# Finer signalling of expert results in the last pairs of blocks, and a new order for the final loads and stores

A Trainium2 kernel in raw Bass, reviewed for correctness before it was run.

## The reference

~~~python
import numpy as np
import jax
import jax.numpy as jnp
def _softmax(x, axis=-1):
    return jax.nn.softmax(x, axis=axis)
def _gelu(x):
    return jax.nn.gelu(x, approximate=True)
def _silu(x):
    return jax.nn.silu(x)
def _sigmoid(x):
    return jax.nn.sigmoid(x)
def _layernorm(x, axis=-1, eps=1e-05):
    m = jnp.mean(x, axis=axis, keepdims=True)
    v = jnp.var(x, axis=axis, keepdims=True)
    return (x - m) / jnp.sqrt(v + eps)
def _scatter_add(tgt, idx, src, axis=0):
    return tgt.at[idx].add(src)
def _segment_sum(src, seg, n):
    return jax.ops.segment_sum(src, seg, n)
kernel_name = 'mk_seq_postln_d1_jaxref_r4_feef26'
def setup_inputs(seed: int=0):
    np.random.seed(seed)
    _w = jnp.asarray
    def _L0_attn_setup():
        import jax, jax.numpy as jnp
        import numpy as np
        B, N, C = (8, 1024, 256)
        key = jax.random.key(seed)
        k1, k2, k3 = jax.random.split(key, 3)
        x = jax.random.normal(k1, (B, N, C), dtype=jnp.float32)
        w_qkv = jax.random.normal(k2, (3 * C, C), dtype=jnp.float32) * C ** (-0.5)
        w_conv1 = jax.random.normal(k3, (C,), dtype=jnp.float32) * C ** (-0.5)
        return {'x': x, 'w_qkv': w_qkv, 'w_conv1': w_conv1}
    _L0_attn_in = _L0_attn_setup()
    def _L0_ffn_setup():
        import jax, jax.numpy as jnp
        import numpy as np
        D = 256
        H = 192
        E = 8
        K = 2
        NS = 2
        ROUTE_SCALE = 1.0
        def _gated_mlp(x, w1, w2):
            h = x @ w1.T
            y, g = jnp.split(h, 2, axis=-1)
            return y * jax.nn.silu(g) @ w2.T
        key = jax.random.key(seed)
        ks = jax.random.split(key, 6)
        s = 0.02
        return {'x': jax.random.normal(ks[0], (2, 256, D), jnp.float32), 'gate_w': jax.random.normal(ks[1], (E, D), jnp.float32) * s, 'W1': jax.random.normal(ks[2], (E, 2 * H, D), jnp.float32) * s, 'W2': jax.random.normal(ks[3], (E, D, H), jnp.float32) * s, 'Ws1': jax.random.normal(ks[4], (2 * NS * H, D), jnp.float32) * s, 'Ws2': jax.random.normal(ks[5], (D, NS * H), jnp.float32) * s}
    _L0_ffn_in = _L0_ffn_setup()
    _d = {'L0_attn_x': _L0_attn_in['x'], 'L0_attn_w_qkv': _L0_attn_in['w_qkv'], 'L0_attn_w_conv1': _L0_attn_in['w_conv1'], 'L0_ffn_gate_w': _L0_ffn_in['gate_w'], 'L0_ffn_W1': _L0_ffn_in['W1'], 'L0_ffn_W2': _L0_ffn_in['W2'], 'L0_ffn_Ws1': _L0_ffn_in['Ws1'], 'L0_ffn_Ws2': _L0_ffn_in['Ws2']}
    _x0 = _d['L0_attn_x']
    _d['L0_attn_x'] = jax.random.normal(jax.random.fold_in(jax.random.key(seed), 1), (2, 2048, 256), dtype=_x0.dtype)
    del _x0
    return _d
def reference(L0_attn_x, L0_attn_w_qkv, L0_attn_w_conv1, L0_ffn_gate_w, L0_ffn_W1, L0_ffn_W2, L0_ffn_Ws1, L0_ffn_Ws2):
    def _L0_attn_ref(x, w_qkv, w_conv1):
        import jax, jax.numpy as jnp
        import numpy as np
        B, N, C = (8, 1024, 256)
        b, n, c = x.shape
        scale = c ** (-0.5)
        qkv = jnp.einsum('bnc,dc->bnd', x, w_qkv)
        q = qkv[..., :c]
        k = qkv[..., c:2 * c]
        v = qkv[..., 2 * c:]
        agent = jnp.einsum('bnc,c->bn', q, w_conv1)
        agent_attn = jax.nn.softmax(jnp.einsum('bn,bnc->bc', agent * scale, k), axis=-1)
        agent_v = jax.nn.softmax(jnp.einsum('bc,bnc->bn', agent_attn, v), axis=-1)
        agent_v = jnp.einsum('bn,bnc->bc', agent_v, v)
        agent_tok = jax.nn.softmax(agent[:, :, None], axis=-1)
        return agent_tok * agent_v[:, None, :]
    def _L0_ffn_ref(x, gate_w, W1, W2, Ws1, Ws2):
        import jax, jax.numpy as jnp
        import numpy as np
        D = 256
        H = 192
        E = 8
        K = 2
        NS = 2
        ROUTE_SCALE = 1.0
        def _gated_mlp(x, w1, w2):
            h = x @ w1.T
            y, g = jnp.split(h, 2, axis=-1)
            return y * jax.nn.silu(g) @ w2.T
        x_shape = x.shape
        xf = x.reshape(-1, D)
        T = xf.shape[0]
        scores = jax.nn.softmax((xf @ gate_w.T).astype(jnp.float32), axis=-1)
        top_vals, top_idx = jax.lax.top_k(scores, K)
        weights = (top_vals * ROUTE_SCALE).astype(x.dtype)
        w_dense = jnp.zeros((T, E), x.dtype).at[jnp.arange(T)[:, None], top_idx].set(weights)
        h = jnp.einsum('td,ehd->teh', xf, W1)
        y, g = jnp.split(h, 2, axis=-1)
        eo = jnp.einsum('teh,edh->ted', y * jax.nn.silu(g), W2)
        z = jnp.einsum('te,ted->td', w_dense, eo)
        z = z + _gated_mlp(xf, Ws1, Ws2)
        return z.reshape(x_shape)
    x = L0_attn_x
    x = _layernorm(x + _L0_attn_ref(x, L0_attn_w_qkv, L0_attn_w_conv1), axis=-1)
    x = _layernorm(x + _L0_ffn_ref(x, L0_ffn_gate_w, L0_ffn_W1, L0_ffn_W2, L0_ffn_Ws1, L0_ffn_Ws2), axis=-1)
    return x
_drawn_inputs = setup_inputs
def setup_inputs(seed=0):
    import zlib
    import numpy as np
    out = dict(_drawn_inputs(seed))
    spreads = {}
    factors = {'L0_ffn_gate_w': 8.0,
     'L0_ffn_W1': 8.0,
     'L0_ffn_W2': 8.0,
     'L0_ffn_Ws1': 2.875,
     'L0_ffn_Ws2': 2.794}
    for name, (base, spread) in spreads.items():
        noise = np.random.default_rng([zlib.crc32(name.encode()), seed]).standard_normal(out[name].shape)
        drawn = base * np.exp(spread * noise) if base else spread * noise
        out[name] = jnp.asarray(drawn.astype(out[name].dtype))
    for name, factor in factors.items():
        out[name] = (out[name] * factor).astype(out[name].dtype)
    return out
~~~

## The kernel before

This version passed the check below.

Parts that the change does not touch are left out, as marked.

~~~python
from contextlib import ExitStack
import numpy as np
import concourse.bass as bass
import concourse.mybir as mybir
F32 = mybir.dt.float32
F32R = mybir.dt.float32r
I32 = mybir.dt.int32
BF16 = mybir.dt.bfloat16
ALU = mybir.AluOpType
ACT = mybir.ActivationFunctionType
AX = mybir.AxisListType
RMAX = bass.bass_isa.ReduceOp.max
RADD = bass.bass_isa.ReduceOp.add
P = 128
B, N, C = 2, 2048, 256
TB = N // P
NT = B * TB
KC = C // P
E, K, H = 8, 2, 192
F = 2 * H
HS = 384
MC = HS // P
G = 4
GT = G * P
NG = NT // G
NP = NG // 2
EPS = 1e-5
NEAREST = 1.5 * 2.0 ** 23
SCALE = float(C) ** -0.5
CAP = B * N + P
BLOCKS = (K * B * N + E * (P - 1)) // P
NBK = -(-BLOCKS // 4) * 4
PAIRS = NBK // 2
IDLE = NBK - K * B * N // P
ROWS = E * CAP + IDLE * P
CX = C + 2 + E
DUMMY = K * B * N
OUTS = DUMMY + NBK * P
HR = H - P
RING = 1536
FULL = 16
FULL_AFTER = 3
PHASES = NG - FULL_AFTER + 3
SEGS = PHASES * E
HIDDEN = 2
HALF = NG - 0.5
assert FULL * P <= K * FULL_AFTER * GT - E * (P - 1) and FULL % 4 == 0
def closed_pairs(groups):
    return -(-((K * int(groups * GT) + E * (P - 1)) // P) // 2)
def width(j):
    return 2 if 2 * j + 1 < BLOCKS else 1
def stored(n, pairs):
    return 16 * sum(width(j) for j in range(n, pairs, 4))
def loaded(j):
    return 16 * sum(width(i) for i in range(j % 4, j + 1, 4))
def post_norm_layer(nc, x, w_qkv, w_kv_t, w_conv, gate_t, w1_t, w2_t, ws1_t, ws2_t, out):
    rows_in = nc.dram_tensor("rows_in", [ROWS, CX], F32, kind="Internal").ap()
    rows_out = nc.dram_tensor("rows_out", [OUTS, C], F32, kind="Internal").ap()
    with ExitStack() as ctx:
        def sb(name, shape, dt=F32):
            return ctx.enter_context(nc.sbuf_tensor(name, shape, dt))
        def sem(name):
            return ctx.enter_context(nc.semaphore(name))
        def pair(name):
            return [sem(f"{name}_even"), sem(f"{name}_odd")]
        xs = sb("xs", [P, NT, C])
        w1hi, w1lo = (sb(f"w1{n}", [P, E, KC, F], F32R) for n in ("hi", "lo"))
        w2hi, w2lo = (sb(f"w2{n}", [P, E, C], F32R) for n in ("hi", "lo"))
        w2rhi, w2rlo = (sb(f"w2r{n}", [P, E, C], F32R) for n in ("hi", "lo"))
        ws1hi, ws1lo = (sb(f"ws1{n}", [P, KC, 2 * HS], F32R) for n in ("hi", "lo"))
        ws2hi, ws2lo = (sb(f"ws2{n}", [P, MC, C], F32R) for n in ("hi", "lo"))
        x2 = [sb(f"x2_{n}", [P, G, CX]) for n in range(2)]
        xthi, xtlo = (sb(f"xt{n}", [P, KC, GT], F32R) for n in ("hi", "lo"))
        hthi, htlo = (sb(f"ht{n}", [P, MC, GT], F32R) for n in ("hi", "lo"))
        mix = sb("mix", [P, 4, GT])
        stage = sb("stage", [P, 2, 3072])
        ones = sb("ones", [P, P])
        ident = sb("ident", [P, P])
        gatef = sb("gatef", [P, KC, E])
        gate = sb("gate", [P, KC, 2, E], F32R)
        wcol = sb("wcol", [P, KC])
        epst = sb("epst", [P, 1])
        tok = sb("tok", [P, B, TB])
        tok2 = sb("tok2", [P, B, TB])
# ... lines 85 to 147 left out
        bank = ctx.enter_context(nc.psum_tensor("bank", [P, 8, 512], F32))
# ... lines 149 to 180 left out
        def last_results(n, k):
            tiles = slice(2 * (n % 2), 2 * (n % 2) + 2)
            return x2[k][:, tiles, 0:C] if n < 2 else spare_mix[:, k, tiles]
        tokf = tok[:].rearrange("p b t -> p (b t)")
        bank_x, bank_h = banks[0:2], [bank[:, 2 + 2 * n:4 + 2 * n] for n in range(2)]
# ... lines 186 to 218 left out
        s_bhp, s_bhhi, s_bht = sem("expert_ht_psum"), sem("expert_ht_hi"), sem("expert_ht")
        s_by, s_byev = sem("expert_out"), sem("expert_row")
        s_st = [sem(f"rows_stored{n}") for n in range(4)]
        s_below, s_tanh, s_weight = sem("logits_below"), sem("tanh"), sem("row_weights")
        s_soft = [sem(f"row_{n}") for n in ("denominators", "reciprocals", "exps", "sums", "shares", "seconds")]
        s_got = [sem(f"results_added{q}") for q in range(NG - 2)]
        s_last_in = [[sem(f"last_results{n}_{k}") for k in range(K)] for n in range(4)]
        s_last_x = [sem(f"last_added{k}") for k in range(K)]
        s_bst, s_var, s_std = sem("ln2_sums"), sem("ln2_stats"), sem("ln2_std")
# ... lines 228 to 234 left out
        DVE = ["g_row", "g", "max", "rcp", "col", "lmax", "mrow", "neg", "prcp", "s_row", "s"]
        PE = ["g", "g_spread", "logits", "col", "r", "lmax_t", "lmax_b", "psum", "s_spread", "value"]
        SCALAR = ["exp", "p"]
        def dve(name):
            return 1 + DVE.index(name)
        def pe_at(name):
            return 1 + PE.index(name)
        def act_at(name):
            return 1 + SCALAR.index(name)
        LN_AHEAD = 2
        EARLY = 10
        DOTS = ([("agent", 0, t) for t in range(TB)] + [("agent", 1, t) for t in range(EARLY)]
                + [("logit", 0, t) for t in range(TB)] + [("agent", 1, t) for t in range(EARLY, TB)]
                + [("logit", 1, t) for t in range(TB)])
        def dot_at(kind, b, t):
            return 1 + DOTS.index((kind, b, t))
        token_bank, max_bank, sum_bank = (banks[5], banks[3]), (banks[6], banks[3]), (banks[7], banks[3])
        NEWTONS = [(0, 2 * G), (2 * G, 4 * G), (4 * G, 6 * G), (6 * G, 7 * G), (7 * G, NT)]
        MEASURED = {19: (0, 0), 20: (0, 1), 21: (1, 0), 22: (1, 1), 24: (2, 0), 25: (2, 1), 27: (3, 0), 28: (3, 1),
                    31: (4, 0), 32: (4, 1), 36: (5, 0)}
        SCALED = {24: 0, 30: 1}
        FINISHED = {25: (0, 0), 26: (0, 1), 27: (1, 0), 28: (1, 1), 31: (2, 0), 32: (2, 1), 33: (3, 0)}
        STATS = [(q, h) for q in range(NG) for h in range(2)]
        def newton_of(t):
            return [n for n, (first, last) in enumerate(NEWTONS) if first <= t < last][0]
        def stat_at(q, h):
            return 1 + STATS.index((q, h))
        SPANS = [slice(0, FULL), slice(FULL, NBK)]
        def spread(n, k):
            at, size = n * F, SPANS[n].stop - SPANS[n].start
            return banks[3][:, at + k * size:at + (k + 1) * size]
        def hidden(g, m):
            return MC * g + m
        def buf(g, m):
            return hidden(g, m) % 2
        def result_bank(j):
            return bank_last if j == PAIRS - 1 else bank_y
        def pairs(step):
            for j in range(PAIRS + 2):
                step(j, lambda d, j=j: j + d if 0 <= j + d < PAIRS else None)
        def parts(s1, s2, a, b, r):
            return ([s1[:].rearrange("p k f -> p (k f)"), s2[:].rearrange("p m c -> p (m c)")]
                    + [a[:, 2 * n:2 * n + 2].rearrange("p e k f -> p (e k f)") for n in range(4)]
                    + [w[:, 4 * n:4 * n + 4].rearrange("p e c -> p (e c)") for w in (b, r) for n in range(2)])
        HI = parts(ws1hi, ws2hi, w1hi, w2hi, w2rhi)
        LO = parts(ws1lo, ws2lo, w1lo, w2lo, w2rlo)
        PIECES = len(HI)
        DMAS = [1, 1, 2, 2, 2, 2, 1, 1, 2, 2]
        RAW = [ring[n % 3][:, 0:HI[n].shape[1]] for n in range(PIECES)]
        @block.sync
        def _(sp):
# ... lines 286 to 323 left out
            def load_rows(j):
                if j >= 4:
                    sp.wait_ge(s_bxp, j - 3)
                    sp.wait_ge(s_to, (j - 4) // 2 + 1)
                for b in range(2 * j, 2 * j + width(j)):
                    r = sp.value_load(brow[0:1, b:b + 1], min_val=0, max_val=ROWS - P)
                    sp.dma_start(xq[j // 2 % 2][:, b % 4], rows_in[bass.ds(r, P), :]).then_inc(s_ld[j % 4], 16)
# ... lines 331 to 337 left out
            share_of = E // (FULL // 2 - 4)
            for j in range(4, FULL // 2):
                load_rows(j)
                for e in range((j - 4) * share_of, (j - 3) * share_of):
                    r = sp.value_load(zrow[0:1, e:e + 1], min_val=0, max_val=ROWS - P)
                    sp.dma_start(rows_in[bass.ds(r, P), :], clear[:]).then_inc(s_pad, 16)
            for n in range(2):
                sp.wait_ge(s_sc[n], 16 * K * G * NP)
            sp.wait_ge(s_pad, 16 * (IDLE + E))
            sp.wait_ge(s_tbl, 2)
            for j in range(FULL // 2, PAIRS):
                load_rows(j)
            results = rows_out[0:DUMMY].rearrange("(k b p j) c -> k b p j c", k=K, b=B, p=P)
            def load_last(n, closed):
                at = TB - 2 * G + 2 * n
                for m in range(4):
                    sp.wait_ge(s_st[m], stored(m, closed))
                for k in range(K):
                    sp.dma_start(last_results(n, k), results[k, B - 1][:, at:at + 2]).then_inc(s_last_in[n][k], 16)
            def store(t, tiles):
                b, j = t // TB, t % TB
                sp.dma_start(out[b].rearrange("(p j) c -> p j c", j=TB)[:, j:j + tiles, :],
                             xs[:, t:t + tiles, :]).then_inc(s_out, 16)
            def store_groups(groups):
                for q in groups:
                    sp.wait_ge(s_fin, 2 * q + 2)
                    store(q * G, G)
            store_groups(range(3))
            for u in range(2):
                sp.wait_ge(s_zev[u], NG)
            for n in range(2):
                load_last(n, closed_pairs(NG - 1))
            load_last(2, closed_pairs(HALF))
            load_last(3, PAIRS)
            store_groups([3, 4, 5, 6])
            sp.wait_ge(s_fin, 2 * NG - 1)
            sp.wait_ge(s_last, 1)
            store(NT - G, 2)
            sp.wait_ge(s_last, 2)
            store(NT - 2, 2)
            sp.wait_ge(s_out, 16 * (NG + 1))
        @block.gpsimd
        def _(pool):
            pool.memset(ones[:], 1.0).then_inc(s_mem, 1)
            pool.memset(ident[:], 0.0)
            pool.memset(epst[:], EPS / 4)
            pool.memset(padded, 0.0).then_inc(s_zero, 1)
            pool.memset(chosen[:], 0.0)
            pool.memset(onesb[:], 1.0)
            pool.memset(half[:], -0.5)
            pool.memset(tri, 1.0)
            pool.memset(clear[:, 0:C], 0.0)
            pool.memset(clear[:, C:CX], float(OUTS)).then_inc(s_mem, 1)
            pool.wait_ge(s_mem, 2)
            pool.affine_select(out=ident[:], in_=ident[:], compare_op=ALU.not_equal, fill=1.0, base=0,
                               pattern=[[-1, P]], channel_multiplier=1)
            pool.affine_select(out=tri, in_=tri, compare_op=ALU.is_gt, fill=0.0, base=0,
                               pattern=[[1, P]], channel_multiplier=-1).then_inc(s_mem, 1)
            pool.wait_ge(s_mem, 3)
            pool.tensor_copy(trib[:], tri)
            pool.iota(begin[:], [[CAP, E]], base=0, channel_multiplier=0, allow_small_or_imprecise_dtypes=True)
            pool.iota(ebase[:], [[CAP, E]], base=0, channel_multiplier=0, allow_small_or_imprecise_dtypes=True)
            pool.iota(eota[:], [[1, E]], base=0, channel_multiplier=0, allow_small_or_imprecise_dtypes=True)
            pool.iota(eblock[:], [[CAP // P, E]], base=0, channel_multiplier=0, allow_small_or_imprecise_dtypes=True)
            pool.iota(jcol[:], [[0, 1]], base=0, channel_multiplier=1, allow_small_or_imprecise_dtypes=True)
            pool.iota(token[:], [[N, B], [1, TB]], base=0, channel_multiplier=TB,
                      allow_small_or_imprecise_dtypes=True)
# ... lines 405 to 412 left out
            def low(n):
                pool.wait_ge(s_whi, n + 1)
                size = HI[n].shape[1]
                width = size if n < 6 else 2 * P
                for at in (slice(c, c + width) for c in range(0, size, width)):
                    ins = pool.tensor_tensor(LO[n][:, at], RAW[n][:, at], HI[n][:, at].bitcast(F32), ALU.subtract)
                ins.then_inc(s_wlo, 1)
            def token_shift(b):
                pool.wait_ge(s_dot, dot_at("agent", b, TB - 1))
# ... lines 422 to 449 left out
                for t in range(G):
                    if t == 2 and 0 < q < NG - 2:
                        rough_rstd(q + 2)
                    for k in range(K):
                        pool.indirect_dma_start(
                            rows_in[0:E * CAP, :], bass.IndirectOffsetOnAxis(slot[:, q * G + t, k:k + 1], 0),
                            x2[q % 2][:, t, :], None).then_inc(s_sc[q % 2], 16)
                if q == 0:
                    rough_rstd(2)
                elif q < 5:
                    low(5 + q)
            results = rows_out[0:DUMMY].rearrange("(k b p j) c -> k b p j c", k=K, b=B, p=P)
            def add_results(q, k):
                if k:
                    pool.wait_ge(s_got[q], 16)
                pool.dma_start(xs[:, q * G:(q + 1) * G, :], results[k, q * G // TB][:, q * G % TB:q * G % TB + G],
                               accum_op=ALU.add).then_inc(s_got[q], 16)
            def rough_rstd2(n):
                first, last = NEWTONS[n]
                tiles = slice(first, last)
                pool.wait_ge(s_var, stat_at(last // G - 1, 1))
                pool.tensor_scalar(ln2[0][:, tiles], mv[:, tiles, 1], EPS, None, ALU.add).then_inc(s_vare, 1)
                pool.wait_ge(s_vare, n + 1)
                pool.tensor_tensor(ln2[1][:, tiles], ln2[0][:, tiles], half[:, 0:last - first], ALU.pow).then_inc(s_rough, 1)
            ADDS = {12: (0, 0), 13: (1, 0), 14: (0, 1), 16: (1, 1), 17: (2, 0), 19: (2, 1), 20: (3, 0), 22: (3, 1), 24: (4, 0),
                    26: (4, 1), 28: (5, 0), 30: (5, 1)}
            ROUGH = {21: 0, 27: 1}
            for j in range(PAIRS):
                if j % 2 == 0:
                    pool.wait_ge(s_to, j // 2 + 1)
                if j in ROUGH:
                    rough_rstd2(ROUGH[j])
                pool.wait_ge(s_byev, j + 1)
                for b in range(width(j)):
                    pool.indirect_dma_start(
                        rows_out[:, :], bass.IndirectOffsetOnAxis(place[:, 2 * j + b:2 * j + b + 1], 0),
                        by[j % 4][:, b * C:(b + 1) * C], None).then_inc(s_st[j % 4], 16)
                if j in ADDS:
                    q, k = ADDS[j]
                    if k == 0:
                        for n in range(4):
                            pool.wait_ge(s_st[n], stored(n, closed_pairs(max(q + 1, FULL_AFTER - 1))))
                        for u in range(2):
                            pool.wait_ge(s_zev[u], q + 1)
                    add_results(q, k)
        @block.scalar
        def _(act):
            def high(n):
                act.wait_ge(s_raw[n], 16 * DMAS[n])
                act.activation(HI[n], RAW[n], ACT.Copy).then_inc(s_whi, 1)
            def token_exp(b):
                act.wait_ge(s_tsh, b + 1)
                act.activation(tok[:, b, :], tok2[:, b, :], ACT.Exp).then_inc(s_tex, 1)
            def channel_exp(b):
                act.wait_ge(s_dve[b], dve("max"))
                if b:
                    act.wait_ge(s_pe[0], pe_at("col"))
                act.activation(att[:], banks[4][:, 0:C], ACT.Exp, bias=small[:, b, 0:1],
                               accum_out=small[:, b, 1:2]).then_inc(s_act[b], 1)
            def value_exp(b):
                act.wait_ge(s_dve[b], dve("neg"))
                act.activation(agent[:, b, :], lv[:, b, :], ACT.Exp, bias=small[:, b, 5:6],
                               accum_out=small[:, b, 6:7]).then_inc(s_act[b], 1)
            def statistics(g, parts=1):
                size = G // parts
                for part in range(parts):
                    tiles = slice(g * G + part * size, g * G + (part + 1) * size)
# ... lines 517 to 538 left out
            def normalise(g):
# ... lines 540 to 543 left out
                for t in range(G):
                    tile = g * G + t
                    ins = act.activation(x2[g % 2][:, t, 0:C], xs[:, tile, :], ACT.Identity,
                                         bias=minus[:, tile:tile + 1], scale=rstd[:, tile:tile + 1])
                ins.then_inc(s_x2, 1)
            def rows_hi(g):
                for k in range(KC):
# ... lines 551 to 558 left out
            def block_hi(j):
                act.wait_ge(s_bxp, j + 1)
                act.activation(bxhi[j % 2][:, 0:C * width(j)], bank_x[j % 2][:, 0:C * width(j)], ACT.Copy).then_inc(s_bxhi, 1)
            act.wait_ge(s_rs, 2)
            for t in range(2):
# ... lines 564 to 588 left out
                if g == 0:
                    value_exp(1)
                    act.preload_act_table(ACT.Silu)
                if g == 1:
                    act.wait_ge(s_pe[1], pe_at("value"))
                    act.activation(att[:], banks[3][:, 0:C], ACT.Copy).then_inc(s_row1, 1)
                if g + LN_AHEAD < NG:
                    statistics(g + LN_AHEAD)
            def finish_tiles(tiles):
                act.wait_ge(s_shift, newton_of(tiles[0]) + 1)
                for t in tiles:
                    ins = act.activation(xs[:, t, :], xs[:, t, :], ACT.Identity, bias=ln2[4][:, t:t + 1],
                                         scale=ln2[3][:, t:t + 1])
                ins.then_inc(s_fin, 1)
            def halves(q, h):
                return range(q * G + 2 * h, q * G + 2 * h + 2)
            def step(i, at):
                if (j := at(1)) is not None and j > 1:
                    block_hi(j)
                if (j := at(0)) is not None:
                    act.wait_ge(s_bh, j + 1)
                    act.activation(bsg[j % 2][:, 0:width(j)], bank_h[j % 2][:, 0:width(j), H:F], ACT.Silu).then_inc(s_bsg, 1)
                if (j := at(-1)) is not None:
                    act.wait_ge(s_bhp, j + 1)
                    act.activation(bhhi[j % 2].rearrange("p b k t -> p (b k t)")[:, 0:C * width(j)],
                                   bank_t[:, 0:C * width(j)], ACT.Copy).then_inc(s_bhhi, 1)
                if (j := at(0)) is not None and j % 2 == 0:
                    act.wait_ge(s_below, j // 2 + 1)
                    act.activation(tanh[:], below[:], ACT.Tanh, scale=0.5).then_inc(s_tanh, 1)
                if i == PAIRS:
                    act.preload_act_table(ACT.Sqrt)
                if (j := at(-2)) is not None:
                    act.wait_ge(s_by, j + 1)
                    if j >= 4:
                        act.wait_ge(s_st[j % 4], stored(j % 4, j))
                    act.wait_ge(s_weight, j // 2 + 1)
                    for b in range(width(j)):
                        at_w = 2 * (j % 2) + b
                        ins = act.activation(by[j % 4][:, b * C:(b + 1) * C], result_bank(j)[:, b * C:(b + 1) * C], ACT.Copy,
                                             scale=weight[:, j // 2 % 2, at_w:at_w + 1])
                    ins.then_inc(s_byev, 1)
                if i in FINISHED:
                    finish_tiles(halves(*FINISHED[i]))
            pairs(step)
            def deviations(n):
                first, last = NEWTONS[n]
                act.wait_ge(s_var, max(stat_at(t // G, t % G // 2) for t in range(first, last)))
                act.activation(ln2[0][:, first:last], mv[:, first:last, 1], ACT.Sqrt, bias=epst[:], scale=0.25).then_inc(s_std, 1)
            def finish(q):
                for h in range(2):
                    finish_tiles(halves(q, h))
            finish_tiles(halves(3, 1))
            deviations(2)
            finish(4)
            deviations(3)
            finish(5)
            finish(6)
            deviations(4)
            act.activation(ln2[4][:, NT - G:NT - G + 1], mv[:, NT - G, 0:1], ACT.Copy, scale=-1.0).then_inc(s_centre, 1)
            act.wait_ge(s_centre, 1)
            act.activation(xs[:, NT - G, :], xs[:, NT - G, :], ACT.Identity,
                           bias=ln2[4][:, NT - G:NT - G + 1]).then_inc(s_centre, 1)
            act.wait_ge(s_centre, 2)
            act.wait_ge(s_fine, len(NEWTONS))
            act.activation(xs[:, NT - G, :], xs[:, NT - G, :], ACT.Copy, scale=ln2[3][:, NT - G:NT - G + 1]).then_inc(s_fin, 1)
        @block.tensor
        def _(pe):
            pe.wait_ge(s_wq, 32)
            pe.wait_ge(s_a, 1)
            for k in range(KC):
                mm = pe.matmul(banks[0][:, 0:C], first[:, k * P:(k + 1) * P], wq[:, k, :],
                               start=(k == 0), stop=(k == KC - 1))
            mm.then_inc(s_apsum, 1)
            def weighted_sum(bank, b, tiles, kind=None):
                for t in tiles:
# ... lines 664 to 666 left out
                    mm = pe.matmul(bank[q, 0:C], padded[:, b, t, :], xs[:, b * TB + t, :], start=(t < 4),
                                   stop=(t >= TB - 4))
                return mm
            def rows_to_columns(at, rows):
                for k in range(KC):
                    mm = pe.matmul(at[:, k * P:(k + 1) * P], rows[:, k * P:(k + 1) * P], ones[:], start=True, stop=True)
                return mm
            def with_matrix(row, spread, matrix):
                for k in range(KC):
                    mm = pe.matmul(row, spread[:, k * P:(k + 1) * P], matrix[:, k, :], start=(k == 0), stop=(k == KC - 1))
                return mm
            def channel_logits(b):
                pe.wait_ge(s_dve[b], dve("g_row"))
# ... lines 680 to 786 left out
            def second_layer(g, t, chunks):
                bank = banks[4 + 2 * buf(g, 1) + t // 2]
                for m in chunks:
                    steps = [(hthi, ws2hi), (htlo, ws2hi), (hthi, ws2lo)]
                    for a, (ht, w) in enumerate(steps):
                        mm = pe.matmul(bank[:, (t % 2) * C:(t % 2 + 1) * C], ht[:, m, t * P:(t + 1) * P],
                                       w[:, m, :], start=(t % 2 == 0 and m == 0 and a == 0),
                                       stop=(m == MC - 1 and a == len(steps) - 1), skip_group_check=True)
                return mm
            def spread_table(n):
                pe.wait_ge(s_entry, n + 1)
# ... lines 798 to 842 left out
            def block_transposes(j):
                pe.wait_ge(s_ld[j % 4], loaded(j))
                for b in range(width(j)):
                    for k in range(KC):
                        mm = pe.transpose(bank_x[j % 2][:, (2 * b + k) * P:(2 * b + k + 1) * P],
# ... lines 848 to 857 left out
            def step(i, at):
                if (j := at(1)) is not None and j > 1:
                    block_transposes(j)
                if (j := at(0)) is not None:
                    if j % 2 == 0 and j:
                        if 2 * j == FULL:
                            pe.wait_ge(s_pack, 2)
                        load_experts(j // 2)
                    if j == 2:
                        spread_table(1)
                    if j == 1:
                        for u in range(2):
                            pe.wait_ge(s_zev[u], NG)
                    pe.wait_ge(s_bx, j + 1)
                    steps = [(bx, w, k) for bx, w in ((bxhi, w1hi), (bxlo, w1hi), (bxhi, w1lo)) for k in range(KC)]
                    for b in range(width(j)):
                        e = ids[2 * j + b]
                        for a, (bx, w, k) in enumerate(steps):
                            mm = pe.matmul(bank_h[j % 2][:, b, 0:F], bx[j % 2][:, (2 * b + k) * P:(2 * b + k + 1) * P],
                                           w[:, bass.ds(e, 1), k, :], start=(a == 0), stop=(a == len(steps) - 1))
                    mm.then_inc(s_bh, 1)
                if (j := at(-1)) is not None:
                    pe.wait_ge(s_bpr, j + 1)
                    if j >= 1:
                        pe.wait_ge(s_bht, j)
                    for b in range(width(j)):
                        for k in range(2):
                            mm = pe.transpose(bank_t[:, (2 * b + k) * P:(2 * b + k + 1) * P],
                                              bprod[j % 2][:, b, k * P:(k + 1) * P], ident[:])
                    mm.then_inc(s_bhp, 1)
                if (j := at(-2)) is not None:
                    pe.wait_ge(s_bht, j + 1)
                    if 1 <= j < PAIRS - 1:
                        pe.wait_ge(s_byev, j)
                    for b in range(width(j)):
                        e = ids.pop(2 * j + b)
                        first, second = bhhi[j % 2][:, b, 0, :], bhhi[j % 2][:, b, 1, :]
                        steps = [(first, w2hi), (bhlo[j % 2][:, b, :], w2hi), (first, w2lo), (second, w2rhi),
                                 (second, w2rlo)]
                        for a, (ht, w) in enumerate(steps):
                            mm = pe.matmul(result_bank(j)[:, b * C:(b + 1) * C], ht, w[:, bass.ds(e, 1), :],
                                           start=(a == 0), stop=(a == len(steps) - 1))
                    mm.then_inc(s_by, 1)
            pairs(step)
        @block.vector
        def _(vec):
            vec.wait_ge(s_wq, 32)
            vec.wait_ge(s_mem, 1)
            for k in range(KC):
                ins = vec.tensor_scalar(first[:, k * P:(k + 1) * P], ones[:], wcol[:, k:k + 1], None, ALU.mult)
            ins.then_inc(s_a, 1)
            def dots(row, dst, kind, b, tiles):
                for t in tiles:
                    tile = b * TB + t
                    vec.wait_ge(s_x[tile // G], 16)
                    nth = dot_at(kind, b, t)
                    if nth > 2:
                        vec.wait_ge(s_dot, nth - 2)
                    vec.tensor_tensor_reduce(junk[:, nth % 2, :], xs[:, tile, :], row, 1.0, 0.0, ALU.mult, ALU.add,
                                             dst[:, b, t:t + 1]).then_inc(s_dot, 1)
            def agents(b, tiles):
                dots(banks[0][:, 0:C], agent, "agent", b, tiles)
            def token_logits(b, tiles):
                vec.wait_ge(s_pe[b], pe_at("r"))
                dots(token_bank[b][:, 0:C], lv, "logit", b, tiles)
            def sums_row(b):
                vec.wait_ge(s_pe[b], pe_at("g"))
                vec.tensor_scalar(grow[b], banks[1 + b][:, 0:C], SCALE, None, ALU.mult).then_inc(s_dve[b], 1)
            def sums_spread(b):
                vec.wait_ge(s_pe[b], pe_at("g_spread"))
                vec.tensor_copy(wide[b], banks[3][:, 0:C]).then_inc(s_dve[b], 1)
            def channel_max(b):
                vec.wait_ge(s_pe[b], pe_at("logits"))
                vec.tensor_reduce(small[:, b, 0:1], banks[4][:, 0:C], AX.X, ALU.max, negate=True).then_inc(s_dve[b], 1)
            def channel_sum(b):
# ... lines 933 to 1020 left out
            def rows_lo(g):
                for k in range(KC):
                    vec.wait_ge(s_xhi, KC * g + k + 1)
                    ins = vec.tensor_tensor(xtlo[:, k, :], banks[k][:], xthi[:, k, :].bitcast(F32), ALU.subtract)
                ins.then_inc(s_xt, 1)
            def route(g):
                row = x2[g % 2]
# ... lines 1028 to 1032 left out
                for t in range(G):
                    ins = vec.max(row[:, t, C + 2:CX], logits[:, t, :])
                ins.then_inc(s_top8, 1)
                vec.wait_ge(s_top8, g + 1)
                vec.sem_inc(s_tick, 1)
                for t in range(G):
                    ins = vec.max_index(i8[:, t, :], row[:, t, C + 2:CX], logits[:, t, :])
                ins.then_inc(s_idx, 1)
                vec.tensor_scalar(row[:, :, C:C + 1], token[:, g * G:(g + 1) * G].unsqueeze(2), 0.0, None, ALU.add)
                vec.wait_ge(s_idx, g + 1)
                for k in range(K):
                    ins = vec.tensor_tensor(sel[:, k], eota[:].unsqueeze(1).broadcast_to([P, G, E]),
                                            i8[:, :, k:k + 1].broadcast_to([P, G, E]), ALU.is_equal)
                ins.then_inc(s_sel, 1)
                vec.tensor_copy(row[:, :, C + 1:C + 2], i8[:, :, 1:2])
                vec.wait_ge(s_sel, g + 1)
                vec.tensor_tensor(chosen[:, 0:G * E].rearrange("p (t e) -> p t e", t=G), sel[:, 0], sel[:, 1],
                                  ALU.add).then_inc(s_m, 1)
            def slots(g):
# ... lines 1052 to 1055 left out
                for k in range(K):
                    ins = vec.tensor_tensor(sel[:, k], sel[:, k], slotf[:], ALU.mult)
                ins.then_inc(s_tmp, 1)
                if g == NG - 1:
                    vec.tensor_tensor(middle[:], begin[:], banks[2][:, 64 + (G + 1) * E:64 + (G + 2) * E], ALU.add)
                vec.tensor_tensor(begin[:], begin[:], banks[2][:, 64 + G * E:64 + (G + 1) * E], ALU.add)
                vec.wait_ge(s_tmp, g + 1)
                for k in range(K):
                    with nc.allow_low_precision(reason="row numbers below 2**24: exact"):
                        ins = vec.tensor_reduce(slot[:, g * G:(g + 1) * G, k:k + 1], sel[:, k], AX.X, ALU.add)
                ins.then_inc(s_slot, 1)
            steps = [0]
            def table(ins):
                steps[0] += 1
                ins.then_inc(s_tb, 1)
                vec.wait_ge(s_tb, steps[0])
            count, blocks = (tc[:, n, :] for n in range(2))
# ... lines 1073 to 1141 left out
            def block_lo(j):
                vec.wait_ge(s_bxhi, j + 1)
                at = slice(0, C * width(j))
                vec.tensor_tensor(bxlo[j % 2][:, at], bank_x[j % 2][:, at], bxhi[j % 2][:, at].bitcast(F32),
                                  ALU.subtract).then_inc(s_bx, 1)
# ... lines 1147 to 1254 left out
            def step(i, at):
# ... lines 1256 to 1260 left out
                if (j := at(0)) is not None:
                    vec.wait_ge(s_bsg, j + 1)
                    used = slice(0, width(j))
                    vec.tensor_tensor(bprod[j % 2][:, used, 0:H], bank_h[j % 2][:, used, 0:H], bsg[j % 2][:, used],
                                      ALU.mult).then_inc(s_bpr, 1)
                    if j % 2 and j < PAIRS - 1:
                        weights(j // 2)
                    if j == 2:
                        rows_of(1)
                if (j := at(-1)) is not None:
                    split = bank_t.rearrange("p (b k t) -> p b k t", b=2, k=2)
                    vec.wait_ge(s_bhhi, j + 1)
                    used = slice(0, width(j))
                    vec.tensor_tensor(bhlo[j % 2][:, used], split[:, used, 0], bhhi[j % 2][:, used, 0].bitcast(F32),
                                      ALU.subtract)
                    vec.tensor_tensor(bhhi[j % 2][HR:P, used, 1], split[0:HR, used, 1],
                                      bhhi[j % 2][0:HR, used, 1].bitcast(F32), ALU.subtract).then_inc(s_bht, 1)
                if i == PAIRS - 1:
                    weights(i // 2)
                if i == 3:
# ... lines 1281 to 1285 left out
            def statistics(q, h):
# ... lines 1287 to 1289 left out
                else:
                    tiles = slice(q * G + 2 * h, q * G + 2 * h + 2)
                    for k in range(K):
                        vec.wait_ge(s_last_in[n][k], 16)
                        vec.tensor_tensor(xs[:, tiles, :], xs[:, tiles, :], last_results(n, k),
                                          ALU.add).then_inc(s_last_x[k], 1)
                        vec.wait_ge(s_last_x[k], n + 1)
                at = 2 * (stat_at(q, h) % 2)
                for t in range(2):
                    ins = vec.bn_stats(bst[:, at + t, :], xs[:, q * G + 2 * h + t, :])
                ins.then_inc(s_bst, 1)
                vec.wait_ge(s_bst, stat_at(q, h))
                for t in range(2):
                    ins = vec.bn_aggr(mv[:, q * G + 2 * h + t, :], bst[:, at + t, :])
                ins.then_inc(s_var, 1)
            def scale_and_shift(n):
                tiles = slice(*NEWTONS[n])
# ... lines 1307 to 1330 left out
            def finish(n, tiles):
                vec.wait_ge(s_fine, n + 1)
                for t in tiles:
                    ins = vec.tensor_scalar(xs[:, t, :], xs[:, t, :], mv[:, t, 0:1], ln2[3][:, t:t + 1], ALU.subtract, ALU.mult)
                ins.then_inc(s_last, 1)
            pairs(step)
            statistics(5, 1)
            statistics(6, 0)
# ... lines 1339 to 1346 left out
def kernel(**inputs):
    import concourse.bacc as bacc
    from concourse.bass_utils import run_bass_kernel_spmd
    def laid(a, *axes):
        return np.ascontiguousarray(np.transpose(inputs[a], axes) if axes else inputs[a])
    nc = bacc.Bacc("TRN2", target_bir_lowering=False, num_devices=1)
    arrays = {
# ... lines 1354 to 1363 left out
    args = [nc.dram_tensor(n, a.shape, mybir.dt.from_np(a.dtype), kind="ExternalInput").ap() for n, a in arrays.items()]
    out = nc.dram_tensor("out", (B, N, C), F32, kind="ExternalOutput").ap()
    post_norm_layer(nc, *args, out)
    r = run_bass_kernel_spmd(nc, [arrays], core_ids=[0])
    return r.results[0]["out"]
~~~

## The change

The change shortens the tail of the expert loop. For the last eight pairs, from `BY_BLOCK = PAIRS - 8` on, TensorE, ScalarE and the GpSimd scatter hand results over one block at a time rather than one pair at a time, so weighting and storing a pair's first block need not wait for its second. `results_signalled` converts a number of pairs into the matching count on `s_by` and `s_byev`. The sync queue also stores group 3 earlier and holds groups 4 to 6 until the last result loads have landed, so that those loads do not compete with bulk output.

~~~diff
--- before.py
+++ after.py
@@ -43,13 +43,16 @@
 PHASES = NG - FULL_AFTER + 3
 SEGS = PHASES * E
 HIDDEN = 2
 HALF = NG - 0.5
+BY_BLOCK = PAIRS - 8
 assert FULL * P <= K * FULL_AFTER * GT - E * (P - 1) and FULL % 4 == 0
 def closed_pairs(groups):
     return -(-((K * int(groups * GT) + E * (P - 1)) // P) // 2)
 def width(j):
     return 2 if 2 * j + 1 < BLOCKS else 1
+def results_signalled(pairs):
+    return pairs + sum(width(j) - 1 for j in range(BY_BLOCK, pairs))
 def stored(n, pairs):
     return 16 * sum(width(j) for j in range(n, pairs, 4))
 def loaded(j):
     return 16 * sum(width(i) for i in range(j % 4, j + 1, 4))
@@ -366,11 +369,14 @@
             for u in range(2):
                 sp.wait_ge(s_zev[u], NG)
             for n in range(2):
                 load_last(n, closed_pairs(NG - 1))
+            store_groups([3])
             load_last(2, closed_pairs(HALF))
             load_last(3, PAIRS)
-            store_groups([3, 4, 5, 6])
+            for k in range(K):
+                sp.wait_ge(s_last_in[3][k], 16)
+            store_groups([4, 5, 6])
             sp.wait_ge(s_fin, 2 * NG - 1)
             sp.wait_ge(s_last, 1)
             store(NT - G, 2)
             sp.wait_ge(s_last, 2)
@@ -478,10 +484,13 @@
                 if j % 2 == 0:
                     pool.wait_ge(s_to, j // 2 + 1)
                 if j in ROUGH:
                     rough_rstd2(ROUGH[j])
-                pool.wait_ge(s_byev, j + 1)
+                if j < BY_BLOCK:
+                    pool.wait_ge(s_byev, results_signalled(j + 1))
                 for b in range(width(j)):
+                    if j >= BY_BLOCK:
+                        pool.wait_ge(s_byev, results_signalled(j) + b + 1)
                     pool.indirect_dma_start(
                         rows_out[:, :], bass.IndirectOffsetOnAxis(place[:, 2 * j + b:2 * j + b + 1], 0),
                         by[j % 4][:, b * C:(b + 1) * C], None).then_inc(s_st[j % 4], 16)
                 if j in ADDS:
@@ -617,17 +626,23 @@
                     act.activation(tanh[:], below[:], ACT.Tanh, scale=0.5).then_inc(s_tanh, 1)
                 if i == PAIRS:
                     act.preload_act_table(ACT.Sqrt)
                 if (j := at(-2)) is not None:
-                    act.wait_ge(s_by, j + 1)
+                    if j < BY_BLOCK:
+                        act.wait_ge(s_by, results_signalled(j + 1))
                     if j >= 4:
                         act.wait_ge(s_st[j % 4], stored(j % 4, j))
                     act.wait_ge(s_weight, j // 2 + 1)
                     for b in range(width(j)):
+                        if j >= BY_BLOCK:
+                            act.wait_ge(s_by, results_signalled(j) + b + 1)
                         at_w = 2 * (j % 2) + b
                         ins = act.activation(by[j % 4][:, b * C:(b + 1) * C], result_bank(j)[:, b * C:(b + 1) * C], ACT.Copy,
                                              scale=weight[:, j // 2 % 2, at_w:at_w + 1])
-                    ins.then_inc(s_byev, 1)
+                        if j >= BY_BLOCK:
+                            ins.then_inc(s_byev, 1)
+                    if j < BY_BLOCK:
+                        ins.then_inc(s_byev, 1)
                 if i in FINISHED:
                     finish_tiles(halves(*FINISHED[i]))
             pairs(step)
             def deviations(n):
@@ -887,18 +902,21 @@
                     mm.then_inc(s_bhp, 1)
                 if (j := at(-2)) is not None:
                     pe.wait_ge(s_bht, j + 1)
                     if 1 <= j < PAIRS - 1:
-                        pe.wait_ge(s_byev, j)
+                        pe.wait_ge(s_byev, results_signalled(j))
                     for b in range(width(j)):
                         e = ids.pop(2 * j + b)
                         first, second = bhhi[j % 2][:, b, 0, :], bhhi[j % 2][:, b, 1, :]
                         steps = [(first, w2hi), (bhlo[j % 2][:, b, :], w2hi), (first, w2lo), (second, w2rhi),
                                  (second, w2rlo)]
                         for a, (ht, w) in enumerate(steps):
                             mm = pe.matmul(result_bank(j)[:, b * C:(b + 1) * C], ht, w[:, bass.ds(e, 1), :],
                                            start=(a == 0), stop=(a == len(steps) - 1))
-                    mm.then_inc(s_by, 1)
+                        if j >= BY_BLOCK:
+                            mm.then_inc(s_by, 1)
+                    if j < BY_BLOCK:
+                        mm.then_inc(s_by, 1)
             pairs(step)
         @block.vector
         def _(vec):
             vec.wait_ge(s_wq, 32)
~~~

## The check

The check is the build for the chip, then a run in the instruction-level simulator with its race detector on. The run must end, and the outputs must be finite and agree with the reference within bounds. The ways it can end:

A. it passes
B. a data race: two accesses to the same memory (SBUF, PSUM or DRAM) that nothing orders, a PSUM bank conflict among them
C. a semaphore race: a wait that different increments can meet, or an increment or clear that is not ordered with a wait and can change what the wait sees
D. deadlock or hang: instructions wait on each other for ever, whether the build finds the cycle, the simulator stops, or the run times out
E. NaN or inf turns up in an output or on the way
F. wrong values: finite, but they differ from the reference by more than the check allows
G. a read of memory that was never written or still holds another tile's data, or an access out of bounds
H. the build refuses the kernel: no space, an operand or instruction that the hardware rules do not allow, or a check of the builder such as low-precision accumulation
I. the chip stops the program with an error

## The review, before the run

**Constants.** `BLOCKS` = 9208 // 128 = 71, `NBK` = 72, `PAIRS` = 36 and `BY_BLOCK` = 28. `width(35)` is 1 and every other width is 2.

**Semaphore counts.** `results_signalled(28)` = 28, (29) = 30, (35) = 42 and (36) = 43.
- TensorE raises `s_by` 28 times for pairs 0–27, 14 times for 28–34 and once for 35, which totals 43. ScalarE raises `s_byev` by the same pattern.
- At j = 28 ScalarE waits for 29 and then 30. At j = 35 it waits for 43. GpSimd uses the same numbers.
- TensorE's `pe.wait_ge(s_byev, results_signalled(j))` waits for 30 at j = 29, which means both blocks of pair 28 are evacuated.
- Each semaphore has one incrementing engine, working in order. Safe in the lines shown.

**`by[j % 4]`.** ScalarE still waits for `stored(j % 4, j)` before rewriting the buffer. GpSimd reads columns 0:256 by DMA while ScalarE writes 256:512, so the SBUF bytes are disjoint. The `s_st` counts are unchanged. Safe.

**Sync queue.**
- `store_groups([3])` needs `s_fin` ≥ 8. Seven increments come from `FINISHED`, and the eighth from `finish_tiles(halves(3, 1))` after ScalarE's pair loop.
- That path needs `s_shift` ≥ 2, which `SCALED` places at step 30. It does not need `load_last(2)` or `load_last(3)`, whose data serves group 7's statistics after the loop. No cycle.
- The waits on `s_last_in[3][k]` follow the issue of those loads.
- Seven group stores plus two half stores give 16 × 9, which matches `16 * (NG + 1)`. Safe.

**The result bank in PSUM deserves the least trust.**
- `bank` has eight banks of 512 fp32. `bank_x` takes banks 0–1 and `bank_h` takes 2–5, leaving two for `bank_t` and `bank_y`.
- `bank_t` uses up to `C * width(j)` = 512 columns, a whole bank. `bank_y` also needs two blocks of 256 columns, so it is the other bank. Its definition is not shown, but the budget leaves nothing else. Both blocks of a pair therefore share one bank.

Before the change, `mm.then_inc(s_by, 1)` followed both blocks, and the next pair waited on `s_byev`. TensorE and ScalarE were therefore never in `bank_y` together.

After the change, at j = 28, TensorE finishes block 0's five matmuls and raises `s_by` to 29. With no wait in between, it starts block 1 into `result_bank(j)[:, 256:512]`. ScalarE passes `results_signalled(j) + b + 1` = 29 and reads `result_bank(j)[:, 0:256]` on all 128 partitions.

Nothing orders that read against block 1's five matmuls. The next wait on `s_byev` belongs to the next pair. The pattern repeats for pairs 28–34. Pair 35 is exempt, having one block and its own `bank_last`.

The columns are disjoint but the bank and quadrants are the same. The Trainium skill's PSUM page states that a TensorE write and a ScalarE read in one bank and quadrant at once collide, even at disjoint columns. It tells authors to guard by bank × quadrant, not by address. A detector that treats PSUM by bank must report this pair. A byte-exact one would let it through, and that is the main route to a pass.

**Values.** Block 1's `start=(a == 0)` clears written-bits over the bank but leaves block 0's data. Block 0 accumulates nothing further, and the old version also read it after that clear. The arithmetic is unchanged, so wrong values, NaN and unwritten reads are unlikely. No new operand form appears for the build to refuse.

Chances: A 0.20, B 0.71, C 0.02, D 0.02, E 0.01, F 0.01, G 0.01, H 0.01, I 0.01.

Forecast: B

## The result

The version failed with a data race.

~~~text
PsumBankConflict: PSUM bank conflict (core 0): Activation READ(bank) and the earlier PE WRITE(bank) both use PSUM bank 7, partitions 0-31, and nothing orders them: the earlier instruction is PE instruction #1970 and engine Activation is only synchronized with PE instructions through #1965. Two engines may not access one 2048-byte PSUM bank within the same 32-partition quadrant at the same time, reads included and whether or not their bytes overlap (here partitions 0-127 on PE and 0-127 on Activation): the bank is one single-ported RAM per partition and the hardware does not arbitrate. On trn2 the NEFF runs to completion and NRT reports TRAINIUM_NC_ERROR_TYPE_PSUM_COLLISION (NRT_EXEC_COMPLETED_WITH_ERR, code 1004), a colliding read can return corrupted data and a colliding Activation or DVE write is mostly dropped; measured for every pairing of a PE write, an Activation read or write and a DVE read or write in one block, clean across quadrants and across banks. Order the two with a semaphore wait, or put them on different banks. (neuron-cc's scheduler fences such pairs, in a pass concourse does not run; Tile serializes the accesses to each PSUM bank.)
Prior Instruction I-7136 :  PE Matmult out=[dt.float32@bank_set+3840:[[4096, 128], [1, 256]]] in=[dt.float32r@w2rlo_set:R[PE_tmp_7134][[2048, 128], [1, 256]], dt.float32r@hthi_set+384:[[1536, 128], [1, 128]]] start_tensor_calc=False stop_tensor_calc=True tile_size=(128, 128) tile_position=(0, 0)  update:S[expert_out]++1
Current Instruction I-2646 : ACT Activation wait:S[expert_out]>=29 out=[dt.float32@stage_set+3920:[[6144, 128], [1, 256]]] in=[dt.float32@bank_set+3584:[[4096, 128], [1, 256]], 0, dt.float32@weight_set:[[8, 128], [1, 1]], 0] func=ActivationFunctionType.Copy  update:S[expert_row]++1
~~~

## The repair

A later version passed the same check. Against the failing version:

~~~diff
--- before.py
+++ after.py
@@ -38,19 +38,19 @@
 OUTS = DUMMY + NBK * P
 HR = H - P
 RING = 1536
 FULL = 16
 FULL_AFTER = 3
 PHASES = NG - FULL_AFTER + 3
 SEGS = PHASES * E
 HIDDEN = 2
 HALF = NG - 0.5
-BY_BLOCK = PAIRS - 8
+BY_BLOCK = PAIRS - 4
 assert FULL * P <= K * FULL_AFTER * GT - E * (P - 1) and FULL % 4 == 0
 def closed_pairs(groups):
     return -(-((K * int(groups * GT) + E * (P - 1)) // P) // 2)
 def width(j):
     return 2 if 2 * j + 1 < BLOCKS else 1
 def results_signalled(pairs):
     return pairs + sum(width(j) - 1 for j in range(BY_BLOCK, pairs))
 def stored(n, pairs):
     return 16 * sum(width(j) for j in range(n, pairs, 4))
@@ -181,19 +181,18 @@
         bhlo = [htlof[:, n * 2 * P:(n + 1) * 2 * P].rearrange("p (b t) -> p b t", b=2) for n in range(2)]
         ln2 = [ln2t[:, n] for n in range(5)]
         spare_mix = mix[:].rearrange("p n t -> p (n t)").rearrange("p (k j c) -> p k j c", k=K, c=C)
         def last_results(n, k):
             tiles = slice(2 * (n % 2), 2 * (n % 2) + 2)
             return x2[k][:, tiles, 0:C] if n < 2 else spare_mix[:, k, tiles]
         tokf = tok[:].rearrange("p b t -> p (b t)")
         bank_x, bank_h = banks[0:2], [bank[:, 2 + 2 * n:4 + 2 * n] for n in range(2)]
         bank_t, bank_y = banks[6], banks[7]
-        bank_last = banks[0]
         s_x = [sem(f"x_loaded{n}") for n in range(NG)]
         s_wq, s_wk, s_wv, s_wvt, s_gate = (sem(f"{n}_loaded") for n in ("wq", "wk", "wv", "wv_t", "gate"))
         s_raw = [sem(f"raw_loaded{n}") for n in range(10)]
         s_whi, s_wlo, s_ghi, s_glo = sem("weights_hi"), sem("weights_lo"), sem("gate_hi"), sem("gate_lo")
         s_mem, s_zero, s_set = sem("cleared"), sem("padding_cleared"), sem("constants")
         s_pad = sem("padding_written")
         s_a, s_apsum = sem("conv_spread"), sem("agent_row")
         s_dve, s_pe, s_act = ([sem(f"att{b}_{n}") for b in range(B)] for n in ("vector", "tensor", "scalar"))
         s_dot = sem("token_dots")
@@ -264,20 +263,22 @@
             return 1 + STATS.index((q, h))
         SPANS = [slice(0, FULL), slice(FULL, NBK)]
         def spread(n, k):
             at, size = n * F, SPANS[n].stop - SPANS[n].start
             return banks[3][:, at + k * size:at + (k + 1) * size]
         def hidden(g, m):
             return MC * g + m
         def buf(g, m):
             return hidden(g, m) % 2
-        def result_bank(j):
-            return bank_last if j == PAIRS - 1 else bank_y
+        def result(j, b):
+            if j >= BY_BLOCK and (b or j == PAIRS - 1):
+                return banks[j % 2][:, 0:C]
+            return bank_y[:, b * C:(b + 1) * C]
         def pairs(step):
             for j in range(PAIRS + 2):
                 step(j, lambda d, j=j: j + d if 0 <= j + d < PAIRS else None)
         def parts(s1, s2, a, b, r):
             return ([s1[:].rearrange("p k f -> p (k f)"), s2[:].rearrange("p m c -> p (m c)")]
                     + [a[:, 2 * n:2 * n + 2].rearrange("p e k f -> p (e k f)") for n in range(4)]
                     + [w[:, 4 * n:4 * n + 4].rearrange("p e c -> p (e c)") for w in (b, r) for n in range(2)])
         HI = parts(ws1hi, ws2hi, w1hi, w2hi, w2rhi)
         LO = parts(ws1lo, ws2lo, w1lo, w2lo, w2rlo)
@@ -364,20 +365,20 @@
             def store_groups(groups):
                 for q in groups:
                     sp.wait_ge(s_fin, 2 * q + 2)
                     store(q * G, G)
             store_groups(range(3))
             for u in range(2):
                 sp.wait_ge(s_zev[u], NG)
             for n in range(2):
                 load_last(n, closed_pairs(NG - 1))
+            load_last(2, closed_pairs(HALF))
             store_groups([3])
-            load_last(2, closed_pairs(HALF))
             load_last(3, PAIRS)
             for k in range(K):
                 sp.wait_ge(s_last_in[3][k], 16)
             store_groups([4, 5, 6])
             sp.wait_ge(s_fin, 2 * NG - 1)
             sp.wait_ge(s_last, 1)
             store(NT - G, 2)
             sp.wait_ge(s_last, 2)
             store(NT - 2, 2)
@@ -630,19 +631,19 @@
                     if j < BY_BLOCK:
                         act.wait_ge(s_by, results_signalled(j + 1))
                     if j >= 4:
                         act.wait_ge(s_st[j % 4], stored(j % 4, j))
                     act.wait_ge(s_weight, j // 2 + 1)
                     for b in range(width(j)):
                         if j >= BY_BLOCK:
                             act.wait_ge(s_by, results_signalled(j) + b + 1)
                         at_w = 2 * (j % 2) + b
-                        ins = act.activation(by[j % 4][:, b * C:(b + 1) * C], result_bank(j)[:, b * C:(b + 1) * C], ACT.Copy,
+                        ins = act.activation(by[j % 4][:, b * C:(b + 1) * C], result(j, b), ACT.Copy,
                                              scale=weight[:, j // 2 % 2, at_w:at_w + 1])
                         if j >= BY_BLOCK:
                             ins.then_inc(s_byev, 1)
                     if j < BY_BLOCK:
                         ins.then_inc(s_byev, 1)
                 if i in FINISHED:
                     finish_tiles(halves(*FINISHED[i]))
             pairs(step)
             def deviations(n):
@@ -896,27 +897,31 @@
                     if j >= 1:
                         pe.wait_ge(s_bht, j)
                     for b in range(width(j)):
                         for k in range(2):
                             mm = pe.transpose(bank_t[:, (2 * b + k) * P:(2 * b + k + 1) * P],
                                               bprod[j % 2][:, b, k * P:(k + 1) * P], ident[:])
                     mm.then_inc(s_bhp, 1)
                 if (j := at(-2)) is not None:
                     pe.wait_ge(s_bht, j + 1)
-                    if 1 <= j < PAIRS - 1:
+                    if 1 <= j <= BY_BLOCK:
                         pe.wait_ge(s_byev, results_signalled(j))
+                    elif j > BY_BLOCK and j < PAIRS - 1:
+                        pe.wait_ge(s_byev, results_signalled(j - 1) + 1)
+                    elif j == PAIRS - 1:
+                        pe.wait_ge(s_byev, results_signalled(j - 1))
                     for b in range(width(j)):
                         e = ids.pop(2 * j + b)
                         first, second = bhhi[j % 2][:, b, 0, :], bhhi[j % 2][:, b, 1, :]
                         steps = [(first, w2hi), (bhlo[j % 2][:, b, :], w2hi), (first, w2lo), (second, w2rhi),
                                  (second, w2rlo)]
                         for a, (ht, w) in enumerate(steps):
-                            mm = pe.matmul(result_bank(j)[:, b * C:(b + 1) * C], ht, w[:, bass.ds(e, 1), :],
+                            mm = pe.matmul(result(j, b), ht, w[:, bass.ds(e, 1), :],
                                            start=(a == 0), stop=(a == len(steps) - 1))
                         if j >= BY_BLOCK:
                             mm.then_inc(s_by, 1)
                     if j < BY_BLOCK:
                         mm.then_inc(s_by, 1)
             pairs(step)
         @block.vector
         def _(vec):
             vec.wait_ge(s_wq, 32)
~~~

## Which parts matter

Each of these was run through the same check:

- only the part of the repair at lines 47 to 47 (from `BY_BLOCK = PAIRS - 8`) of the failing version: failed with a data race, as before
- only the part of the repair at lines 373 to 374 (from `store_groups([3])`) of the failing version: failed with a data race, as before
- the repair without its part at lines 47 to 47 (from `BY_BLOCK = PAIRS - 8`) of the failing version: failed with a data race, as before
- the repair without its part at lines 190 to 190 (from `bank_last = banks[0]`) of the failing version: passed the check
- the repair without its part at lines 373 to 374 (from `store_groups([3])`) of the failing version: passed the check

## Why

**The fault.** For pairs from `BY_BLOCK` on, TensorE now signals inside the block loop:

```
if j >= BY_BLOCK:
    mm.then_inc(s_by, 1)
```

ScalarE waits for `results_signalled(j) + b + 1` and then reads `result_bank(j)[:, b * C:(b + 1) * C]`. Both blocks of a two-block pair still lie in `bank_y`, which is `banks[7]`. The finer handshake was introduced without separating the storage.

**The message.**
- `BY_BLOCK` is 36 − 8 = 28 and `results_signalled(28)` is 28. The activation with `wait:S[expert_out]>=29` is therefore pair 28, block 0.
- Its input `bank_set+3584` is 7 × 512, column 0 of bank 7.
- The matmul's output `bank_set+3840` is 256 columns further on, which is block 1's half.
- It reads `w2rlo` with `stop_tensor_calc=True`, so it is the last of block 1's five steps.
- ScalarE is synchronized through PE #1965 and the conflict is with #1970. The gap of five agrees with block 1's five matmuls after block 0's signal.

In the lines shown TensorE waits on `s_byev` at most once per pair, before block 0. Nothing holds block 1's writes back until ScalarE has read block 0. By the code, pairs 29–34 have the same shape. The message printed is for pair 28.

**What removes it.** `result(j, b)` puts block 1 of the two-block pairs that are still signalled by block in `banks[j % 2]` and leaves their block 0 in `bank_y`. TensorE's output and ScalarE's input both use it. The concurrent accesses now fall in different banks, which cures the fault rather than silencing the check.

`BY_BLOCK = PAIRS - 4` is also needed, because `banks[j % 2]` is `bank_x[j % 2]`. At step j + 3 TensorE transposes pair j + 4 into that same bank, before it waits on `s_byev` for pair j + 1. No earlier TensorE wait shown covers ScalarE's read of pair j's block 1. With 28, pairs 28–31 meet the transposes of pairs 32–35. With 32, pair j + 4 does not exist.

The runs agree. The repair without line 47 still failed with a data race, though its message is not printed, so the clash with the transposes is read from the code. Line 47 alone also failed; by the code, the two blocks of pair 32 would still share bank 7.

Taking over the bank is ordered on the other side too. For pairs 32 and 33, the first to take each bank, at step j + 2 TensorE's `pe.wait_ge(s_bx, j + 1)`, with its j being pair j + 2, follows the last reads of that pair's transposed rows. It comes before pair j's results are written.

**The new waits.**
- Pairs 33 and 34 wait for `results_signalled(j - 1) + 1`. That frees block 0's half of `bank_y` and, for pair 34, implies that block 1 of pair 32, in the same `banks[0]`, has been read.
- Pair 35 waits for `results_signalled(34)` = 36, so pair 33's use of bank 1 is over.

By the code, the old `results_signalled(j)` waits would also order these accesses. The new ones chiefly let TensorE start sooner. That variant was not run.

**Unrelated lines.** Removing `bank_last` and swapping `store_groups([3])` with `load_last(2, ...)` do not matter: the repair passed without each of them in turn, and the swap alone still failed. The `result()` definition, its uses and the waits were not run apart from one another.

## On a chip

It would be expected to do harm. The Trainium skill's PSUM page says a TensorE write and a ScalarE read in the same bank and quadrant at once raise `PSUM_COLLISION` (status 1004) and can corrupt the read even at disjoint columns, and the tool message says the same. In the code the signal that releases the read leaves TensorE free to go straight on to block 1 in that bank, so an overlap is to be expected; no run on a chip is shown.

## The review in hindsight

The forecast and the cause were both right. The deciding step was to ask what holds TensorE after block 0's signal: "With no wait in between, it starts block 1 into `result_bank(j)[:, 256:512]`." The review joined that to the rule that columns do not separate accesses within a bank.

`bank_y`'s definition was left out, and the review derived it by counting: two banks for `bank_x`, four for `bank_h`, one for `bank_t` and one left over. The repair's context confirms `banks[6], banks[7]`. The wait value 29 reappears in the tool message, and pair 28 and the five matmuls can be worked out from it.

It also kept the semaphore counts, which are consistent, apart from the bank question, and so did not take correct counts for enough ordering. It cleared the sync-queue reordering, and the part runs bear that out. No real flaw shows.

## What to carry to other kernels

When a handshake is split from a whole buffer into pieces, check what the producer does right after the first piece's signal. In PSUM, unless a wait orders the two engines, the pieces must lie in different banks or quadrants, because disjoint columns of one bank do not separate two engines. When a piece is moved to a borrowed bank, find the next write that the bank's usual owner makes and what orders it: here the repair with the old `BY_BLOCK` still raced and, by the code, the later value leaves no transposes to come into a borrowed bank.
